# A change to a kernel

A Trainium2 kernel in raw Bass for eight cores. Each change is traced through the code before it is run; then its result is given, and at the end why.

## The inputs

From the reference program:

~~~python
kernel_name = 'mk_seq_preln_d1_jaxref_2048_41bc7e'
def setup_inputs(seed: int = 0):
    np.random.seed(seed)
    _w = jnp.asarray
    def _L0_attn_setup():
        import jax, jax.numpy as jnp
        import numpy as np
        B, S, DIM = (2, 2048, 2048)
        H, HD = (16, 128)
        WIN = 512
        ROPE_BASE = 10000.0
        INIT_STD = 0.02
        def _rope(x, cos, sin):
            x1 = x[..., 0::2]
            x2 = x[..., 1::2]
            c = cos[None, None]
            s = sin[None, None]
            r1 = x1 * c - x2 * s
            r2 = x1 * s + x2 * c
            return jnp.stack([r1, r2], axis=-1).reshape(x.shape)
        key = jax.random.key(seed)
        ks = jax.random.split(key, 5)
        x = jax.random.normal(ks[0], (B, S, DIM), dtype=jnp.float32)
        Wq = jax.random.normal(ks[1], (DIM, DIM), dtype=jnp.float32) * INIT_STD
        Wk = jax.random.normal(ks[2], (DIM, DIM), dtype=jnp.float32) * INIT_STD
        Wv = jax.random.normal(ks[3], (DIM, DIM), dtype=jnp.float32) * INIT_STD
        Wo = jax.random.normal(ks[4], (DIM, DIM), dtype=jnp.float32) * INIT_STD
        return {'x': x, 'Wq': Wq, 'Wk': Wk, 'Wv': Wv, 'Wo': Wo}
    _L0_attn_in = _L0_attn_setup()
    def _L0_ffn_setup():
        import jax, jax.numpy as jnp
        import numpy as np
        key = jax.random.key(seed)
        k1, k2, k3, k4, k5 = jax.random.split(key, 5)
        B, L, H, N = (2, 2048, 2048, 8192)
        x = jax.random.normal(k1, (B, L, H), dtype=jnp.float32)
        W0 = jax.random.normal(k2, (N, H), dtype=jnp.float32) * (1.0 / np.sqrt(H))
        bias0 = jax.random.normal(k3, (N,), dtype=jnp.float32) * 0.02
        W1 = jax.random.normal(k4, (H, N), dtype=jnp.float32) * (1.0 / np.sqrt(N))
        bias1 = jax.random.normal(k5, (H,), dtype=jnp.float32) * 0.02
        return {'x': x, 'W0': W0, 'bias0': bias0, 'W1': W1, 'bias1': bias1}
    _L0_ffn_in = _L0_ffn_setup()
    _d = {
        "L0_attn_x": _L0_attn_in["x"],
        "L0_attn_Wq": _L0_attn_in["Wq"],
        "L0_attn_Wk": _L0_attn_in["Wk"],
        "L0_attn_Wv": _L0_attn_in["Wv"],
        "L0_attn_Wo": _L0_attn_in["Wo"],
        "L0_ffn_W0": _L0_ffn_in["W0"],
        "L0_ffn_bias0": _L0_ffn_in["bias0"],
        "L0_ffn_W1": _L0_ffn_in["W1"],
        "L0_ffn_bias1": _L0_ffn_in["bias1"],
    }
    _x0 = _d["L0_attn_x"]
    _d["L0_attn_x"] = jax.random.normal(jax.random.fold_in(jax.random.key(seed), 1), (2, 8192, 2048), dtype=_x0.dtype)
    del _x0
    return _d
~~~

## The kernel

This version passes the check below. Parts that the changes do not touch are left out, as marked.

~~~python
import numpy as np
import ml_dtypes
from contextlib import ExitStack
import concourse.bass as bass
import concourse.mybir as mybir
from concourse.bass_utils import run_bass_kernel_spmd
F32 = mybir.dt.float32
BF16 = mybir.dt.bfloat16
U16 = mybir.dt.uint16
AF = mybir.ActivationFunctionType
OP = mybir.AluOpType
BF = ml_dtypes.bfloat16
B, S, D, H, HD, WIN = 2, 8192, 2048, 16, 128, 512
TOWN = 2048
CTX = TOWN + WIN
DFF = 8192
SCALE = float(HD) ** -0.5
NEGM = -1.0e9
EPS = 1e-5
NU = 8
NT1 = CTX // 128
NT2 = TOWN // 128
NPROJ = 28 * NU
NITEM = NPROJ + 4 * NT2
NSTEP = 32 * NU
NGRP = NSTEP // 4
WR1 = 8
WR2 = 5
NKC, NVC, NQC = 6, 6, 4
KB = 1024
def proj_items():
    items = []
    for u in range(NU):
        for b in range(5):
            items += [("K", u, b, 0), ("K", u, b, 1), ("V", u, b, 0), ("V", u, b, 1)]
            if b:
                items += [("Q", u, b, 0), ("Q", u, b, 1)]
    for t in range(NT2):
        items += [("Y", t, fc, 0) for fc in range(4)]
    return items
ITEMS = proj_items()
ITEM_AT = {it: k for k, it in enumerate(ITEMS)}
LAST_OF_BLOCK = {(u, b): max(k for k, it in enumerate(ITEMS[:NPROJ]) if it[1:3] == (u, b))
                 for u in range(NU) for b in range(5)}
ROPES = [k for k, it in enumerate(ITEMS) if it[0] in "KQ"]
ROPE_NO = {k: r for r, k in enumerate(ROPES)}
VS = [k for k, it in enumerate(ITEMS) if it[0] == "V"]
V_NO = {k: r for r, k in enumerate(VS)}
DREL = [k for k, it in enumerate(ITEMS) if it[0] != "V"]
DREL_NO = {k: r for r, k in enumerate(DREL)}
def step_of(i):
    u, r = divmod(i, 32)
    qb, r = divmod(r, 8)
    hh, qc = divmod(r, 4)
    return u, qb, hh, qc
def last_step(u, qb):
    return (u * 4 + qb) * 8 + 7
def step_slot(i):
    u, r = divmod(i, 32)
    if u == 0:
        pos = 23 + r * 23 / 32
    elif u == 1:
        pos = 46 + r * 6 / 8
    else:
        pos = 28 * u + 14 + r * 7 / 8
    return int(4 * pos)
def ln_slot(t):
    b, j = divmod(t, 4)
    return (2, 6, 10, 13)[j] if b == 1 else 16 + 24 * (b - 2) + 6 * j + 1
def plan():
    at = {}
    for i in range(NSTEP):
        h = step_slot(i)
        assert h not in at
        at[h] = i
    for d in range(4):
        at[step_slot(NSTEP - 1) + 4 * (d + 1)] = NSTEP + d
    lns = {ln_slot(t): t for t in range(4, NT1)}
    lds = {ln_slot(t) + 2: t for t in range(4, NT1)}
    ev = [("X", t) for t in range(4)]
    ev += [("LS", 0), ("LC", 0), ("X", 4), ("TB", 0), ("LS", 1), ("LT", 0), ("LC", 1), ("X", 5),
           ("LS", 2), ("LT", 1), ("LD", 0), ("LC", 2), ("X", 6), ("LS", 3), ("LT", 2), ("LD", 1),
           ("LC", 3), ("X", 7), ("LT", 3), ("LD", 2), ("LD", 3),
           ("LS", 4), ("LC", 4), ("X", 8), ("TB", 1), ("LS", 5)]
    blocks = {4 * LAST_OF_BLOCK[(u, b)] + 4: 5 * u + b for u in range(NU) for b in range(5)}
    turn = {}
    outs = {}
    lnr = {4 * (NPROJ + 4 * t + 4) + 1: t for t in range(NT2 - 1)}
    lnp = {4 * (NPROJ + 4 * t + 4) + 2 * j + 2: (t, j) for t in range(NT2 - 1) for j in range(4)}
    lt2 = []
    for h in range(4 * NITEM):
        k, q = divmod(h, 4)
        i = at.get(h)
        if q == 0 and k:
            ev.append(("RA", k - 1))
        if h in lds:
            ev.append(("LD", lds[h]))
        if i is not None:
            if i >= 7 and (i - 7) % 4 == 0:
                ev.append(("M", (i - 7) // 4))
            if i < NSTEP:
                ev.append(("S", i))
            if 1 <= i <= NSTEP:
                ev.append(("E", i - 1))
        if q == 0 and k >= 2 and ITEMS[k - 2][0] in "KQ":
            ev.append(("RD", k - 2))
        if q == 0 and k and ITEMS[k - 1][0] == "Y":
            ev.append(("RD", k - 1))
            if ITEMS[k - 1][2] == 3:
                ev.append(("LA", ITEMS[k - 1][1]))
        if i is not None:
            if 2 <= i <= NSTEP + 1:
                ev.append(("N", i - 2))
            if 3 <= i <= NSTEP + 2:
                turn[h + 1] = i - 3
            if i >= 7 and (i - 7) % 4 == 0:
                outs[h + 1] = (i - 7) // 4
        if h in lns:
            t = lns[h]
            ev.append(("LT", t))
            if t + 1 < NT1:
                ev.append(("LC", t + 1))
            if t + 2 < NT1:
                ev.append(("LS", t + 2))
            if t + 5 < NT1:
                ev.append(("X", t + 5))
            if t + 1 == NT1 - 1:
                ev.append(("MSK", 0))
        if h in blocks and blocks[h] + 2 < 5 * NU:
            ev.append(("TB", blocks[h] + 2))
        ev.append(("P", k, q))
        if h in turn:
            ev.append(("T", turn[h]))
        if h in outs:
            ev.append(("O", outs[h]))
        if h in lnr:
            ev.append(("LR", lnr[h]))
        if h in lnp:
            ev.append(("LP",) + lnp[h])
        if ITEMS[k][0] == "Y" and q == 3:
            w = k - NPROJ
            if w % 4 == 1 and w >= 5:
                lt2.append(("T2", (w - 5) // 4, 0))
            if w % 4 == 2 and w >= 6:
                lt2.append(("T2", (w - 6) // 4, 1))
        if lt2 and h not in turn and h - 1 not in turn:
            ev.append(lt2.pop(0))
    ev += lt2
    ev += [("RD", NITEM - 1), ("LA", NT2 - 1)] + [("LR", NT2 - 1)] + [("LP", NT2 - 1, j) for j in range(4)]
    ev += [("F1", 0, 0), ("T2", NT2 - 1, 0),
           ("F1", 0, 1), ("T2", NT2 - 1, 1)]
    ev += [("F1", 0, n) for n in range(2, 64)]
    ev += [("F2", 0, fc) for fc in range(4)]
    ev += [("F1", 1, n) for n in range(64)]
    ev += [("F2", 1, fc) for fc in range(4)]
    return ev
PLAN = plan()
T_USE = {}
for _e in PLAN:
    if _e[0] in ("T", "T2"):
        T_USE[_e] = len(T_USE)
def evicted(k):
    if ITEMS[k][0] == "V":
        return "sVev", V_NO[k] + 1
    return "sDrel", DREL_NO[k] + 1
def f2_order():
    order = [(t, n) for t in range(8) for n in range(8)]
    order += [(t, n) for n in range(8, 56) for t in range(8)]
    order += [(t, n) for t in range(8) for n in range(56, 64)]
    return order
F2_ORDER = f2_order()
def f2_piece_end(fc_no, q):
    if q >= 14:
        return "sF2", 8 * fc_no + 8
    return "sW1", 13 * fc_no + max(q, 1)
def ring2(j):
    half, r = divmod(j, 128)
    if r < 64:
        return half, "w0", r, 0
    return half, "w1", (r - 64) // 16, (r - 64) % 16
def ring2_end(j):
    half, kind, a, q = ring2(j)
    if kind == "w0":
        return "sF1", 64 * half + a + 1
    return f2_piece_end(4 * half + a, q)
def build_nc():
    nc = bass.Bass("TRN2", target_bir_lowering=False, dynamic_dma_scratch_size=16384)
    def dram_in(name, shape, dtype=F32):
        return nc.dram_tensor(name, shape, dtype, kind="ExternalInput").ap()
# ... lines 190 to 200 left out
    o_sp = nc.dram_tensor("o_sp", [4, 128, 8192], BF16, kind="Internal").ap()
    y_sp = nc.dram_tensor("y_sp", [TOWN, D], F32, kind="Internal").ap()
    l2_sp = nc.dram_tensor("l2_sp", [2, 128, 8, 2048], BF16, kind="Internal").ap()
    out = nc.dram_tensor("out", [TOWN, D], F32, kind="ExternalOutput").ap()
    base = (nc.sbuf_base + 63) // 64 * 64
    def sb(name, cols, dtype, kb):
        return nc.alloc_sbuf_tensor_at(name, [128, cols], dtype, offset=base + int(kb * KB))
    ln1T = [sb(f"ln1T{b}", 8192, BF16, 16 * b) for b in range(5)]
    wr = [sb(f"wr{j}", 2048, BF16, 80 + 4 * j) for j in range(WR1)]
# ... lines 210 to 235 left out
    idm = sb("idm_s", 128, BF16, 204)
# ... lines 237 to 248 left out
    with ctx:
        e = ctx.enter_context
        psA = e(nc.psum_tensor("psA", [128, 1024], F32))
        psB = e(nc.psum_tensor("psB", [128, 1024], F32))
        psS = e(nc.psum_tensor("psS", [128, 1024], F32))
        psTO = e(nc.psum_tensor("psTO", [128, 1024], F32))
        wide = [psA, psB, psS, psTO]
        psS16 = psS.bitcast(BF16)
        psT16 = psTO.bitcast(BF16)
        def bank(n):
            return wide[n // 2][:, (n % 2) * 512:(n % 2) * 512 + 512]
        names = (["sIdm", "sEps", "sB0", "sMsk", "sHal", "sHm", "sSt", "sAl", "sLn", "sLT", "sLda", "sLdb",
# ... lines 261 to 263 left out
                 + [f"sX{j}" for j in range(4)] + [f"sTab{j}" for j in range(2)]
                 + [f"sWr{j}" for j in range(WR1)] + [f"sWf{j}" for j in range(WR2)]
                 + [f"sWo{j}" for j in range(4)] + [f"sOst{j}" for j in range(2)]
                 + [f"sOT{j}" for j in range(2)] + [f"sXy{j}" for j in range(3)]
                 + [f"sYst{j}" for j in range(3)] + [f"sL2s{j}" for j in range(2)]
                 + [f"sYb{j}" for j in range(8)] + [f"sOut{j}" for j in range(8)])
        sem = {n: e(nc.semaphore(n)) for n in names}
        def chunk_end(u, b):
            return last_step(u, min(b, 3))
        with nc.Block() as blk:
            @blk.gpsimd
            def _(p):
                for j in range(6 * NU):
                    u, r = divmod(j, 6)
                    if 1 <= j <= 7:
                        p.wait_ge(sem["sSt"], (2, 3, 3, 5, 6, 14, 14)[j - 1])
                    if j >= WR1:
                        uo, ro = divmod(j - WR1, 6)
                        kind = ("K", "K", "V", "V", "Q", "Q")[ro]
                        which = (0, 1, 1, 1, 0, 1)[ro]
                        p.wait_ge(sem["sP"], ITEM_AT[(kind, uo, 4, which)] + 1)
                    p.dma_start(wr[j % WR1][:], wqkv[j, :, :]).then_inc(sem[f"sWr{j % WR1}"], 16)
                for fc in range(4):
                    p.wait_ge(sem["sP"], LAST_OF_BLOCK[(NU - 1, fc)] + 1)
                    for q in range(4):
                        p.dma_start(wo[fc][:, q * 2048:(q + 1) * 2048],
                                    wo_r[4 * fc + q, :, :]).then_inc(sem[f"sWo{fc}"], 16)
                p.wait_ge(sem["sO"], NGRP)
                for j in range(256):
                    half, kind, a, q = ring2(j)
                    if j < WR2:
                        p.wait_ge(sem["sP"], NPROJ + 24 + 8 * j)
                    else:
                        name, value = ring2_end(j - WR2)
                        p.wait_ge(sem[name], value)
                    src = w0_r[a, :, :] if kind == "w0" else w1_r[16 * a + q, :, :]
                    p.dma_start(wf[j % WR2][:], src).then_inc(sem[f"sWf{j % WR2}"], 16)
            @blk.sync
            def _(s):
                s.dma_start(idm[:], idm_in).then_inc(sem["sIdm"], 16)
                yload = [0]
                def ost_done(grp):
                    for j in range(2):
                        n = (grp - j) // 2 + 1
                        if n > 0:
                            s.wait_ge(sem[f"sOst{j}"], 16 * n)
                def load_yb(ei):
                    half, r = divmod(ei, 32)
                    fc, t = divmod(r, 8)
                    if ei >= 8:
                        s.wait_ge(sem[f"sOut{t}"], 16 * (ei // 8))
                    row = (half * 8 + t) * 128
                    s.dma_start(yb[t][:], y_sp[row:row + 128, fc * 512:(fc + 1) * 512]
                                ).then_inc(sem[f"sYb{t}"], 16)
                for ev in PLAN:
                    if ev[0] == "X":
                        t = ev[1]
                        if t >= 4:
                            s.wait_ge(sem["sLn"], t - 3)
                        s.dma_start(xb[t % 4][:], x_ctx[t * 128:(t + 1) * 128, :]
                                    ).then_inc(sem[f"sX{t % 4}"], 16)
                    elif ev[0] == "TB":
                        n = ev[1]
                        if n >= 2:
                            uo, bo = divmod(n - 2, 5)
                            lastk = max(k for k in ROPES if k <= LAST_OF_BLOCK[(uo, bo)])
                            s.wait_ge(sem["sKQ"], ROPE_NO[lastk] + 1)
                        s.dma_start(tab[n % 2][:], tab_in[n % 5, :, :]
                                    ).then_inc(sem[f"sTab{n % 2}"], 16)
                    elif ev[0] == "MSK":
                        s.wait_ge(sem["sLn"], NT1 - 1)
                        s.dma_start(msk[:], msk_in).then_inc(sem["sMsk"], 16)
                        s.dma_start(hal[:], hal_in).then_inc(sem["sHal"], 16)
# ... lines 337 to 348 left out
                    elif ev[0] == "P" and ev[2] == 0:
                        k = ev[1]
                        w = k - NPROJ
                        if w == -4:
                            s.wait_ge(sem["sP"], LAST_OF_BLOCK[(NU - 2, 4)] + 1)
                            s.dma_start(yt[0][:], x_ctx[WIN:WIN + 128, :]
                                        ).then_inc(sem["sXy0"], 16)
                        if w == -2:
                            s.wait_ge(sem["sP"], ITEM_AT[("K", NU - 1, 4, 1)] + 1)
                            s.dma_start(yt[1][:], x_ctx[WIN + 128:WIN + 256, :]
                                        ).then_inc(sem["sXy1"], 16)
                        if w == 1:
                            s.wait_ge(sem["sP"], NPROJ)
                            s.dma_start(yt[2][:], x_ctx[WIN + 256:WIN + 384, :]
                                        ).then_inc(sem["sXy2"], 16)
# ... lines 364 to 366 left out
                        if w == 18:
                            ost_done(4 * (8 * (NU - 1)) // 4 + 5)
                            s.wait_ge(sem["sP"], NPROJ + 16)
                            s.dma_start(oT[0][:], o_sp[2, :, :]).then_inc(sem["sOT0"], 16)
                        if w == 34:
                            ost_done(NGRP - 1)
                            s.wait_ge(sem["sP"], NPROJ + 32)
                            s.dma_start(oT[1][:], o_sp[3, :, :]).then_inc(sem["sOT1"], 16)
                        if w == 46:
# ... lines 376 to 397 left out
                    elif ev[0] == "F1":
                        if ev[1:] == (0, 60):
                            s.wait_ge(sem["sTc"], len(T_USE))
                            for j in range(3):
                                s.wait_ge(sem[f"sYst{j}"], 16 * ((NT2 - 1 - j) // 3 + 1))
# ... lines 403 to 418 left out
                        if 4 * half + fc < 7:
                            for t in range(8):
                                load_yb(32 * half + 8 * fc + 8 + t)
                for t in range(8):
                    s.wait_ge(sem[f"sOut{t}"], 16 * 8)
            @blk.tensor
            def _(tn):
                tn.wait_ge(sem["sIdm"], 16)
                for ev in PLAN:
                    if ev[0] == "LT":
                        t = ev[1]
                        tn.wait_ge(sem["sLn"], t + 1)
                        if t >= 2:
                            tn.wait_ge(sem["sLda"], t - 1)
                        if t >= 4:
                            tn.wait_ge(sem["sLdb"], t - 3)
                        pt = (psS16, psT16)[t % 2]
                        for ic in range(16):
                            ins = tn.transpose(pt[:, ic * 128:(ic + 1) * 128],
                                               lnb[t % 2][:, ic * 128:(ic + 1) * 128], idm[:])
                        ins.then_inc(sem["sLT"], 1)
                    elif ev[0] == "P":
                        k, q = ev[1:]
                        kind, u, b, x = ITEMS[k]
                        pb = bank(k % 4)
                        if q == 0:
                            if k >= 4:
                                name, value = evicted(k - 4)
                                tn.wait_ge(sem[name], value)
                            if kind in "KVQ":
                                if u == 0 and kind == "K" and x == 0:
                                    tn.wait_ge(sem["sLda"], 4 * (b + 1))
                                    tn.wait_ge(sem["sLdb"], 4 * b + 2)
                                if (kind == "K" and b == 0) or (kind == "Q" and b == 1):
                                    j = 6 * u + x + (4 if kind == "Q" else 0)
                                    tn.wait_ge(sem[f"sWr{j % WR1}"], 16 * (j // WR1 + 1))
                                if kind == "V" and b == 0 and x == 0:
                                    for j in (6 * u + 2, 6 * u + 3):
                                        tn.wait_ge(sem[f"sWr{j % WR1}"], 16 * (j // WR1 + 1))
                            else:
                                if u == 0:
                                    tn.wait_ge(sem[f"sWo{b}"], 64)
                                if u % 4 == 0 and b == 0:
                                    tn.wait_ge(sem[f"sOT{(u // 4) % 2}"], 16 * (u // 8 + 1))
                        if kind in "KQ":
                            w = wr[(6 * u + x + (4 if kind == "Q" else 0)) % WR1]
                            for i in range(4 * q, 4 * q + 4):
                                ins = tn.matmul(pb, w[:, i * 128:(i + 1) * 128],
                                                ln1T[b][:, i * 512:(i + 1) * 512],
                                                start=(i == 0), stop=(i == 15))
                        elif kind == "V":
                            half, i0 = q // 2, q % 2 * 8
                            tt = 2 * x + half
                            pv = pb[:, half * 256:half * 256 + 256]
                            w = wr[(6 * u + 2 + i0 // 8) % WR1]
                            for i in range(i0, i0 + 8):
                                ins = tn.matmul(pv, ln1T[b][:, i * 512 + tt * 128:
                                                            i * 512 + (tt + 1) * 128],
                                                w[:, (i % 8) * 256:(i % 8 + 1) * 256],
                                                start=(i == 0), stop=(i == 15))
                        else:
                            ob = oT[(u // 4) % 2]
                            for h in range(4 * q, 4 * q + 4):
                                ins = tn.matmul(pb, ob[:, h * 512 + (u % 4) * 128:
                                                       h * 512 + (u % 4 + 1) * 128],
                                                wo[b][:, h * 512:(h + 1) * 512],
                                                start=(h == 0), stop=(h == 15))
                        if q == 3:
                            ins.then_inc(sem["sP"], 1)
                    elif ev[0] == "S":
                        i = ev[1]
                        u, qb, hh, qc = step_of(i)
                        if hh == 0 and qc == 0:
                            lastk = ITEM_AT[("Q", u, qb + 1, 1)]
                            tn.wait_ge(sem["sKQ"], ROPE_NO[lastk] + 1)
                        if i:
                            tn.wait_ge(sem["sTtr"], i)
                        else:
                            tn.wait_ge(sem["sLda"], NT1)
                            tn.wait_ge(sem["sLdb"], NT1 - 2)
                        qt = qc_[(4 * u + qb) % NQC][:, hh * 512 + qc * 128:hh * 512 + (qc + 1) * 128]
                        k0 = kc[(5 * u + qb) % NKC]
                        k1 = kc[(5 * u + qb + 1) % NKC]
                        n0 = 512 - qc * 128
                        cuts = sorted({0, n0, 512, 640})
                        for lo, hi in zip(cuts[:-1], cuts[1:]):
                            kt, c0 = (k0, hh * 512 + qc * 128) if lo < n0 else (k1, hh * 512 - n0)
                            ins = tn.matmul(psS[:, lo:hi], qt, kt[:, c0 + lo:c0 + hi],
                                            start=True, stop=True)
                        ins.then_inc(sem["sS"], 1)
                    elif ev[0] == "T":
                        i = ev[1]
# ... lines 511 to 514 left out
                        for j in range(4):
                            ins = tn.transpose(psT16[:, j * 128:(j + 1) * 128],
                                               pex[i % 4][:, j * 128:(j + 1) * 128], idm[:])
                        ins.then_inc(sem["sT"], 1)
                    elif ev[0] == "O":
                        gi = ev[1]
                        u, qb, hh, _q = step_of(4 * gi)
                        tn.wait_ge(sem["sTri"], gi + 1)
                        tn.wait_ge(sem["sVev"], V_NO[ITEM_AT[("V", u, qb + 1, 1)]] + 1)
                        if gi:
                            tn.wait_ge(sem["sOe"], gi)
                        for n, jc in enumerate((3, 4, 0, 1, 2, 5, 6, 7)):
# ... lines 527 to 536 left out
                            ins = tn.matmul(psTO[:, 512 + lo * 128:512 + (hi + 1) * 128], vt, src,
                                            start=(n == 0), stop=(n == 7))
                        ins.then_inc(sem["sO"], 1)
                    elif ev[0] == "T2":
                        t, r = ev[1:]
# ... lines 542 to 544 left out
                        for jj in range(8):
                            ic = 8 * r + jj
                            ins = tn.transpose(psT16[:, jj * 128:(jj + 1) * 128],
                                               ln2b[t % 2][:, ic * 128:(ic + 1) * 128], idm[:])
                        ins.then_inc(sem["sT"], 1)
                    elif ev[0] == "F1":
                        half, n = ev[1:]
# ... lines 552 to 565 left out
                        for i in range(16):
                            for c in range(2):
                                ins = tn.matmul(pp[:, c * 512:(c + 1) * 512],
                                                wf[j % WR2][:, i * 128:(i + 1) * 128],
                                                lv[:, 4 * c:4 * c + 4, i, :],
                                                start=(i == 0), stop=(i == 15))
                        ins.then_inc(sem["sF1"], 1)
                    elif ev[0] == "F2":
                        half, fc = ev[1:]
# ... lines 575 to 577 left out
                        for t, n in F2_ORDER:
# ... lines 579 to 600 left out
                            if n == 63:
                                ins.then_inc(sem["sF2"], 1)
                            elif t == 7 and n % 4 == 3 and 7 <= n < 56:
                                ins.then_inc(sem["sW1"], 1)
            @blk.scalar
            def _(sc):
                al = [0]
                sc.wait_ge(sem["sEps"], 1)
                sc.activation(rstdl[:, 3:4], eps_t[:], AF.Ln, bias=eps_t[:])
                def rstd_chain(t, done):
                    j = t % 4
                    sc.wait_ge(sem[done[0]], done[1])
                    sc.activation(rstdl[:, j:j + 1], aggr[:, 2 * j + 1:2 * j + 2], AF.Ln,
                                  bias=eps_t[:]).then_inc(sem["sAl"], 1)
                    al[0] += 1
                    sc.wait_ge(sem["sAl"], al[0])
                    sc.activation(rstd[:, j:j + 1], rstdl[:, j:j + 1], AF.Exp,
                                  scale=-0.5).then_inc(sem["sAl"], 1)
                    al[0] += 1
                    sc.wait_ge(sem["sAl"], al[0])
                    sc.activation(nmr[:, j:j + 1], nmean[:, j:j + 1], AF.Identity,
                                  scale=rstd[:, j:j + 1]).then_inc(sem["sAl"], 1)
                    al[0] += 1
                def normalise(t, dst, src):
                    j = t % 4
                    return sc.activation(dst, src, AF.Identity, scale=rstd[:, j:j + 1],
                                         bias=nmr[:, j:j + 1])
                for ev in PLAN:
                    if ev[0] == "LC":
                        t = ev[1]
                        rstd_chain(t, ("sSt", t + 1))
                        sc.wait_ge(sem["sAl"], al[0])
                        if t >= 2:
                            sc.wait_ge(sem["sLT"], t - 1)
                        normalise(t, lnb[t % 2][:], xb[t % 4][:]).then_inc(sem["sLn"], 1)
                    elif ev[0] == "LD":
                        t = ev[1]
                        sc.wait_ge(sem["sLT"], t + 1)
                        dst = ln1T[t // 4][:].rearrange("p (i s) -> p i s", i=16)[
                            :, 8:16, (t % 4) * 128:(t % 4 + 1) * 128]
                        pt = (psS16, psT16)[t % 2]
                        if t >= 2:
                            sc.copy(dst, pt[:, 1024:2048].rearrange("p (i s) -> p i s", i=8)
                                    ).then_inc(sem["sLdb"], 1)
                    elif ev[0] == "RA":
                        k = ev[1]
                        kind, u, b, x = ITEMS[k]
                        pb = bank(k % 4)
                        if kind == "Y":
                            continue
                        sc.wait_ge(sem["sP"], k + 1)
                        if kind in "KQ":
                            r = ROPE_NO[k]
                            if r >= 2:
                                sc.wait_ge(sem["sRp"], r - 1)
                            pr = wide[(k % 4) // 2]
                            c0 = (k % 2) * 512
                            sc.copy(e2[r % 2][0:64, :], pr[64:128, c0:c0 + 512])
                            sc.copy(e2[r % 2][64:128, :], pr[0:64, c0:c0 + 512]
                                    ).then_inc(sem["sE2"], 1)
                        else:
                            c = 5 * u + b
                            if c >= NVC:
                                uo, bo = divmod(c - NVC, 5)
                                sc.wait_ge(sem["sO"], chunk_end(uo, bo) // 4 + 1)
                            sc.copy(vc[c % NVC][:, x * 512:(x + 1) * 512], pb
# ... lines 667 to 684 left out
                    elif ev[0] == "O":
                        gi = ev[1]
                        sc.wait_ge(sem["sO"], gi + 1)
                        if gi >= 2:
                            sc.wait_ge(sem[f"sOst{gi % 2}"], 16 * (gi // 2))
                        sc.copy(ost[gi % 2][:], psTO[:, 512:1024]).then_inc(sem["sOe"], 1)
                    elif ev[0] == "LR":
                        t = ev[1]
# ... lines 693 to 696 left out
                        sc.wait_ge(sem["sAl"], nmr_at)
# ... lines 698 to 714 left out
            def _(v):
                v.memset(eps_t[:], EPS).then_inc(sem["sEps"], 1)
                nst = [0]
                for ev in PLAN:
                    if ev[0] == "LS":
# ... lines 720 to 723 left out
                        for q in range(4):
                            ins = v.bn_stats(stats[:, so + 6 * q:so + 6 * q + 6],
                                             xb[j][:, q * 512:(q + 1) * 512])
                        ins.then_inc(sem["sRec"], 1)
                        nst[0] += 1
                        v.wait_ge(sem["sRec"], nst[0])
                        v.bn_aggr(aggr[:, 2 * j:2 * j + 2], stats[:, so:so + 24]
                                  ).then_inc(sem["sRec"], 1)
                        nst[0] += 1
                        v.wait_ge(sem["sRec"], nst[0])
                        v.tensor_scalar(nmean[:, j:j + 1], aggr[:, 2 * j:2 * j + 1], -1.0, None,
                                        OP.mult).then_inc(sem["sSt"], 1)
                    elif ev[0] == "LD":
                        t = ev[1]
                        ni = 16 if t < 2 else 8
                        v.wait_ge(sem["sLT"], t + 1)
                        dst = ln1T[t // 4][:].rearrange("p (i s) -> p i s", i=16)[
                            :, 0:ni, (t % 4) * 128:(t % 4 + 1) * 128]
                        pt = (psS16, psT16)[t % 2]
                        v.tensor_copy(dst, pt[:, 0:ni * 128].rearrange("p (i s) -> p i s", i=ni)
                                      ).then_inc(sem["sLda"], 1)
                    elif ev[0] == "RD":
                        k = ev[1]
                        kind, u, b, x = ITEMS[k]
                        pb = bank(k % 4)
                        if kind in "KQ":
                            r = ROPE_NO[k]
                            n = 5 * u + b
# ... lines 752 to 771 left out
                        elif kind == "Y":
                            t, fc = u, b
                            j = t % 3
                            if fc == 0:
                                v.wait_ge(sem[f"sXy{j}"], 16 * (t // 3 + 1))
                            v.wait_ge(sem["sP"], k + 1)
                            yc = yt[j][:, fc * 512:(fc + 1) * 512]
                            v.tensor_tensor(yc, pb, yc, OP.add).then_inc(sem["sDrel"], 1)
                            v.wait_ge(sem["sDrel"], DREL_NO[k] + 1)
                            so = (t % 2) * 24
# ... lines 782 to 789 left out
                                  ).then_inc(sem["sRec"], 1)
                        nst[0] += 1
                        v.wait_ge(sem["sRec"], nst[0])
                        v.tensor_scalar(nmean[:, j:j + 1], aggr[:, 2 * j:2 * j + 1], -1.0, None,
                                        OP.mult).then_inc(sem["sYs"], 1)
                    elif ev[0] == "S":
                        i = ev[1]
                        u, qb, hh, qc = step_of(i)
                        if i == 0:
                            v.wait_ge(sem["sMsk"], 16)
                            v.wait_ge(sem["sHal"], 16)
                            v.wait_ge(sem["sLn"], NT1)
                        if i >= 2:
                            v.wait_ge(sem["sE"], i - 1)
# ... lines 804 to 809 left out
                        v.copy_predicated(psS[:, 0:128], msk[:, 0:128].bitcast(U16),
                                          psS[:, 512:640]).then_inc(sem["sMka"], 1)
                        v.wait_ge(sem["sMka"], i + 1)
                        v.tensor_scalar(sneg[i % 2][:], psS[:, 0:512], -SCALE, 3.0e38,
# ... lines 814 to 828 left out
                        v.reciprocal(rec[:, c:c + 1], sums[:, c:c + 1]).then_inc(sem["sRec"], 1)
                        nst[0] += 1
                        v.wait_ge(sem["sRec"], nst[0])
# ... lines 832 to 855 left out
    return nc
def _host_prep(inputs):
    x = np.asarray(inputs["L0_attn_x"], dtype=np.float32)
    wq = np.asarray(inputs["L0_attn_Wq"], dtype=np.float32)
# ... lines 860 to 866 left out
    perm = np.concatenate([
        h * HD + np.concatenate([np.arange(0, HD, 2), np.arange(1, HD, 2)])
        for h in range(H)])
    def by_head(w):
        return w.T[:, perm].reshape(16, 128, H, HD).transpose(2, 1, 0, 3).reshape(NU, 2, 128, 2048)
    wv_r = wv.T.reshape(2, 8, 128, NU, 256).transpose(3, 0, 2, 1, 4).reshape(NU, 2, 128, 2048)
# ... lines 873 to 882 left out
    idm = np.eye(128, dtype=BF)
    p = np.arange(128)[:, None]
    w = np.arange(128)[None, :]
    msk = np.ascontiguousarray(np.concatenate([w <= p, p > w, p <= w], axis=1).astype(BF))
    def per_core_inputs(core):
        q = core % 4
        b = core // 4
# ... lines 890 to 908 left out
    return [per_core_inputs(c) for c in range(8)]
def kernel(**inputs):
    in_maps = _host_prep(inputs)
    nc = build_nc()
    res = run_bass_kernel_spmd(nc, in_maps, core_ids=list(range(8)))
    x = np.asarray(inputs["L0_attn_x"])
    full = np.empty((B, S, D), dtype=np.float32)
    for c in range(8):
        b, q = c // 4, c % 4
        full[b, q * TOWN:(q + 1) * TOWN, :] = res.results[c]["out"]
    return full
~~~

## The check

Each version is built for the chip and then run in the instruction-level simulator with its race detector on. The run must end, and the outputs must be finite and agree with the reference within bounds. A version can fail by a data race, a semaphore race, a deadlock, NaN or inf, wrong values, a read of memory that it has not written, or a refusal by the build. The simulator fills memory that was never written with NaN and refuses most reads of bytes that still belong to an earlier tile.

## Change 1, to the kernel above

~~~diff
--- before.py
+++ after.py
@@ -64,9 +64,48 @@
     else:
         pos = 28 * u + 14 + r * 7 / 8
     return int(4 * pos)
-def ln_slot(t):
-    b, j = divmod(t, 4)
-    return (2, 6, 10, 13)[j] if b == 1 else 16 + 24 * (b - 2) + 6 * j + 1
+def tiles_of_block(b, turns):
+    k0, k1, v0 = (ITEM_AT[(kind, 0, b, x)] for kind, x in (("K", 0), ("K", 1), ("V", 0)))
+    ev = []
+    for j in range(4):
+        ev += [("P", k0, j), ("P", k1, j)] + turns[j]
+        ev += [("P", v0 + j // 2, 2 * (j % 2)), ("P", v0 + j // 2, 2 * (j % 2) + 1)]
+        if j == 1:
+            ev.append(("RA", v0))
+    return ev
+def prologue():
+    def p(k, qs=range(4)):
+        return [("P", k, q) for q in qs]
+    def turn(t):
+        ev = [("LT", t), ("LD", t)]
+        if t + 1 < NT1:
+            ev.append(("LC", t + 1))
+        if t + 2 < NT1:
+            ev.append(("LS", t + 2))
+        return ev
+    ev = [("X", t) for t in range(4)] + [("TB", 0)] + [("X", t) for t in range(4, 8)]
+    ev += [("TB", 1), ("X", 8), ("X", 9), ("TB", 2)] + [("X", t) for t in range(10, 14)]
+    ev += [("TB", 3)] + [("X", t) for t in range(14, 18)] + [("TB", 4), ("X", 18), ("X", 19),
+                                                            ("MSK", 0)]
+    ev += [("LS", 0), ("LC", 0), ("LS", 1), ("LT", 0), ("WU", 20, 1), ("LC", 1), ("LD", 0),
+           ("LS", 2), ("LT", 1), ("WU", 28, 2), ("LC", 2), ("LD", 1), ("LS", 3), ("LT", 2),
+           ("WU", 28, 3), ("LC", 3), ("LD", 2), ("LT", 3), ("LD", 3)]
+    ev += p(0) + [("RA", 0)] + p(1) + [("RA", 1), ("RD", 0)]
+    ev += p(2, (0, 1)) + p(3, (0, 1)) + [("RD", 1), ("LS", 4)] + p(2, (2, 3)) + [("RA", 2)]
+    ev += [("LC", 4), ("LS", 5)] + p(3, (2, 3)) + [("RA", 3), ("WU", 44, 4)] + turn(4)
+    ev += tiles_of_block(1, [[("WU", 8, 5)] + turn(5), [("WU", 8, 6)] + turn(6),
+                             [("WU", 8, 7), ("LT", 7), ("LD", 7), ("LS", 8)], []])
+    ev += [("RA", 4), ("RD", 4), ("RA", 5), ("RD", 5), ("LC", 8), ("LS", 9), ("RA", 7)]
+    ev += p(8) + turn(8) + [("RA", 8)] + p(9) + [("RD", 8), ("RA", 9), ("RD", 9)]
+    ev += tiles_of_block(2, [turn(9), turn(10), turn(11), turn(12)])
+    ev += [("RA", 10), ("RD", 10), ("RA", 11), ("RD", 11), ("RA", 13)]
+    ev += p(14) + [("RA", 14)] + p(15, (0,)) + turn(13) + p(15, (1, 2, 3))
+    ev += [("RD", 14), ("RA", 15), ("RD", 15)]
+    ev += tiles_of_block(3, [turn(14), turn(15), turn(16), turn(17)])
+    ev += [("RA", 16), ("RD", 16), ("RA", 17), ("RD", 17), ("RA", 19)]
+    ev += p(20, (0, 1)) + turn(18) + p(20, (2, 3)) + [("RA", 20)] + p(21, (0,)) + turn(19)
+    ev += p(21, (1, 2, 3))
+    return ev
 def plan():
     at = {}
     for i in range(NSTEP):
@@ -75,26 +114,18 @@
         at[h] = i
     for d in range(4):
         at[step_slot(NSTEP - 1) + 4 * (d + 1)] = NSTEP + d
-    lns = {ln_slot(t): t for t in range(4, NT1)}
-    lds = {ln_slot(t) + 2: t for t in range(4, NT1)}
-    ev = [("X", t) for t in range(4)]
-    ev += [("LS", 0), ("LC", 0), ("X", 4), ("TB", 0), ("LS", 1), ("LT", 0), ("LC", 1), ("X", 5),
-           ("LS", 2), ("LT", 1), ("LD", 0), ("LC", 2), ("X", 6), ("LS", 3), ("LT", 2), ("LD", 1),
-           ("LC", 3), ("X", 7), ("LT", 3), ("LD", 2), ("LD", 3),
-           ("LS", 4), ("LC", 4), ("X", 8), ("TB", 1), ("LS", 5)]
+    ev = prologue()
     blocks = {4 * LAST_OF_BLOCK[(u, b)] + 4: 5 * u + b for u in range(NU) for b in range(5)}
     turn = {}
     outs = {}
     lnr = {4 * (NPROJ + 4 * t + 4) + 1: t for t in range(NT2 - 1)}
     lnp = {4 * (NPROJ + 4 * t + 4) + 2 * j + 2: (t, j) for t in range(NT2 - 1) for j in range(4)}
     lt2 = []
-    for h in range(4 * NITEM):
+    for h in range(88, 4 * NITEM):
         k, q = divmod(h, 4)
         i = at.get(h)
         if q == 0 and k:
             ev.append(("RA", k - 1))
-        if h in lds:
-            ev.append(("LD", lds[h]))
         if i is not None:
             if i >= 7 and (i - 7) % 4 == 0:
                 ev.append(("M", (i - 7) // 4))
@@ -115,17 +146,6 @@
                 turn[h + 1] = i - 3
             if i >= 7 and (i - 7) % 4 == 0:
                 outs[h + 1] = (i - 7) // 4
-        if h in lns:
-            t = lns[h]
-            ev.append(("LT", t))
-            if t + 1 < NT1:
-                ev.append(("LC", t + 1))
-            if t + 2 < NT1:
-                ev.append(("LS", t + 2))
-            if t + 5 < NT1:
-                ev.append(("X", t + 5))
-            if t + 1 == NT1 - 1:
-                ev.append(("MSK", 0))
         if h in blocks and blocks[h] + 2 < 5 * NU:
             ev.append(("TB", blocks[h] + 2))
         ev.append(("P", k, q))
@@ -156,9 +176,12 @@
     return ev
 PLAN = plan()
 T_USE = {}
+P_DONE = {}
 for _e in PLAN:
     if _e[0] in ("T", "T2"):
         T_USE[_e] = len(T_USE)
+    if _e[0] == "P" and _e[2] == 3:
+        P_DONE[_e[1]] = len(P_DONE) + 1
 def evicted(k):
     if ITEMS[k][0] == "V":
         return "sVev", V_NO[k] + 1
@@ -275,8 +298,12 @@
             def _(p):
                 for j in range(6 * NU):
                     u, r = divmod(j, 6)
-                    if 1 <= j <= 7:
-                        p.wait_ge(sem["sSt"], (2, 3, 3, 5, 6, 14, 14)[j - 1])
+                    if j == 0:
+                        p.wait_ge(sem["sX2"], 16)
+                    if j == 4:
+                        p.wait_ge(sem["sX2"], 32)
+                    if j in (6, 7):
+                        p.wait_ge(sem["sSt"], 12 + j)
                     if j >= WR1:
                         uo, ro = divmod(j - WR1, 6)
                         kind = ("K", "K", "V", "V", "Q", "Q")[ro]
@@ -320,6 +347,8 @@
                         t = ev[1]
                         if t >= 4:
                             s.wait_ge(sem["sLn"], t - 3)
+                        if t in (4, 8):
+                            s.wait_ge(sem[f"sWr{t // 2}"], 16)
                         s.dma_start(xb[t % 4][:], x_ctx[t * 128:(t + 1) * 128, :]
                                     ).then_inc(sem[f"sX{t % 4}"], 16)
                     elif ev[0] == "TB":
@@ -425,13 +454,20 @@
             def _(tn):
                 tn.wait_ge(sem["sIdm"], 16)
                 for ev in PLAN:
-                    if ev[0] == "LT":
+                    if ev[0] == "WU":
+                        t = ev[2]
+                        if t >= 2:
+                            tn.wait_ge(sem["sLda"], t - 1)
+                        for _j in range(ev[1]):
+                            tn.matmul((psS, psTO)[t % 2][:, 0:128], idm[:], idm[:],
+                                      start=True, stop=True)
+                    elif ev[0] == "LT":
                         t = ev[1]
                         tn.wait_ge(sem["sLn"], t + 1)
                         if t >= 2:
                             tn.wait_ge(sem["sLda"], t - 1)
-                        if t >= 4:
-                            tn.wait_ge(sem["sLdb"], t - 3)
+                        if t >= 10:
+                            tn.wait_ge(sem["sLdb"], t - 9)
                         pt = (psS16, psT16)[t % 2]
                         for ic in range(16):
                             ins = tn.transpose(pt[:, ic * 128:(ic + 1) * 128],
@@ -441,33 +477,49 @@
                         k, q = ev[1:]
                         kind, u, b, x = ITEMS[k]
                         pb = bank(k % 4)
+                        by_tile = u == 0 and 1 <= b <= 3 and kind in "KV"
+                        if by_tile and kind == "K" and x == 0:
+                            t = 4 * b + q
+                            tn.wait_ge(sem["sLda"], t + 1)
+                            if t >= 8:
+                                tn.wait_ge(sem["sLdb"], t - 7)
+                        if kind == "V" and u == 0 and b == 0 and q == 2 and x == 0:
+                            tn.wait_ge(sem["sWr3"], 16)
                         if q == 0:
                             if k >= 4:
                                 name, value = evicted(k - 4)
                                 tn.wait_ge(sem[name], value)
                             if kind in "KVQ":
-                                if u == 0 and kind == "K" and x == 0:
+                                if u == 0 and kind == "K" and x == 0 and not by_tile:
                                     tn.wait_ge(sem["sLda"], 4 * (b + 1))
-                                    tn.wait_ge(sem["sLdb"], 4 * b + 2)
+                                    if b:
+                                        tn.wait_ge(sem["sLdb"], 4 * b - 4)
                                 if (kind == "K" and b == 0) or (kind == "Q" and b == 1):
                                     j = 6 * u + x + (4 if kind == "Q" else 0)
                                     tn.wait_ge(sem[f"sWr{j % WR1}"], 16 * (j // WR1 + 1))
                                 if kind == "V" and b == 0 and x == 0:
-                                    for j in (6 * u + 2, 6 * u + 3):
+                                    for j in (6 * u + 2, 6 * u + 3)[:2 if u else 1]:
                                         tn.wait_ge(sem[f"sWr{j % WR1}"], 16 * (j // WR1 + 1))
                             else:
                                 if u == 0:
                                     tn.wait_ge(sem[f"sWo{b}"], 64)
                                 if u % 4 == 0 and b == 0:
                                     tn.wait_ge(sem[f"sOT{(u // 4) % 2}"], 16 * (u // 8 + 1))
-                        if kind in "KQ":
+                        if kind == "K" and by_tile:
+                            w = wr[x]
+                            for i in range(16):
+                                ins = tn.matmul(pb[:, q * 128:(q + 1) * 128],
+                                                w[:, i * 128:(i + 1) * 128],
+                                                ln1T[b][:, i * 512 + q * 128:i * 512 + (q + 1) * 128],
+                                                start=(i == 0), stop=(i == 15))
+                        elif kind in "KQ":
                             w = wr[(6 * u + x + (4 if kind == "Q" else 0)) % WR1]
                             for i in range(4 * q, 4 * q + 4):
                                 ins = tn.matmul(pb, w[:, i * 128:(i + 1) * 128],
                                                 ln1T[b][:, i * 512:(i + 1) * 512],
                                                 start=(i == 0), stop=(i == 15))
                         elif kind == "V":
-                            half, i0 = q // 2, q % 2 * 8
+                            half, i0 = (q % 2, q // 2 * 8) if u == b == 0 else (q // 2, q % 2 * 8)
                             tt = 2 * x + half
                             pv = pb[:, half * 256:half * 256 + 256]
                             w = wr[(6 * u + 2 + i0 // 8) % WR1]
@@ -475,7 +527,8 @@
                                 ins = tn.matmul(pv, ln1T[b][:, i * 512 + tt * 128:
                                                             i * 512 + (tt + 1) * 128],
                                                 w[:, (i % 8) * 256:(i % 8 + 1) * 256],
-                                                start=(i == 0), stop=(i == 15))
+                                                start=(i == 0 and (half == 0 or u + b > 0)),
+                                                stop=(i == 15 and (half == 1 or u + b > 0)))
                         else:
                             ob = oT[(u // 4) % 2]
                             for h in range(4 * q, 4 * q + 4):
@@ -495,7 +548,7 @@
                             tn.wait_ge(sem["sTtr"], i)
                         else:
                             tn.wait_ge(sem["sLda"], NT1)
-                            tn.wait_ge(sem["sLdb"], NT1 - 2)
+                            tn.wait_ge(sem["sLdb"], NT1 - 8)
                         qt = qc_[(4 * u + qb) % NQC][:, hh * 512 + qc * 128:hh * 512 + (qc + 1) * 128]
                         k0 = kc[(5 * u + qb) % NKC]
                         k1 = kc[(5 * u + qb + 1) % NKC]
@@ -635,20 +688,21 @@
                         normalise(t, lnb[t % 2][:], xb[t % 4][:]).then_inc(sem["sLn"], 1)
                     elif ev[0] == "LD":
                         t = ev[1]
+                        if t < 8:
+                            continue
                         sc.wait_ge(sem["sLT"], t + 1)
                         dst = ln1T[t // 4][:].rearrange("p (i s) -> p i s", i=16)[
                             :, 8:16, (t % 4) * 128:(t % 4 + 1) * 128]
                         pt = (psS16, psT16)[t % 2]
-                        if t >= 2:
-                            sc.copy(dst, pt[:, 1024:2048].rearrange("p (i s) -> p i s", i=8)
-                                    ).then_inc(sem["sLdb"], 1)
+                        sc.copy(dst, pt[:, 1024:2048].rearrange("p (i s) -> p i s", i=8)
+                                ).then_inc(sem["sLdb"], 1)
                     elif ev[0] == "RA":
                         k = ev[1]
                         kind, u, b, x = ITEMS[k]
                         pb = bank(k % 4)
                         if kind == "Y":
                             continue
-                        sc.wait_ge(sem["sP"], k + 1)
+                        sc.wait_ge(sem["sP"], P_DONE[k])
                         if kind in "KQ":
                             r = ROPE_NO[k]
                             if r >= 2:
@@ -735,7 +789,7 @@
                                         OP.mult).then_inc(sem["sSt"], 1)
                     elif ev[0] == "LD":
                         t = ev[1]
-                        ni = 16 if t < 2 else 8
+                        ni = 16 if t < 8 else 8
                         v.wait_ge(sem["sLT"], t + 1)
                         dst = ln1T[t // 4][:].rearrange("p (i s) -> p i s", i=16)[
                             :, 0:ni, (t % 4) * 128:(t % 4 + 1) * 128]
~~~

### Trace

1. Hunk by hunk.
- `ln_slot` goes; `tiles_of_block`, `prologue` and its inner `turn` arrive: they list X, TB, MSK, LS, LC, WU, LT, LD, P, RA and RD for tiles 0..19 and items 0..21.
- `plan` starts from `prologue()`, and its loop from h=88; the lns/lds insertions go.
- `P_DONE` numbers the items by finishing order.
- gpsimd: weights 0..3 follow sX2≥16, 4 and 5 follow sX2≥32, 6 and 7 follow sSt≥18 and ≥19.
- sync: X4 waits sWr2, X8 waits sWr4.
- tensor: WU matmuls into psS/psTO; the sLdb thresholds shift; K goes by tile for u=0, b=1..3; V of block 0 is interleaved by halves.
- scalar: LD only for t≥8; RA waits P_DONE. vector: LD copies 16 chunks for t<8.

2. Does the gpsimd/sync cross-wait close a cycle? j=0 needs X2, which waits for nothing. X4 needs `sem["sWr2"]` 16, from j=2 after X2. j=4 needs X6, which needs sLn≥3, from X0..X2 only. X8 needs sWr4, after X6. No cycle. j=6 needs sSt≥18, and LS17 does not depend on wr[6], whose first reader is item 28.

3. Can sync stick at a table? TB2 precedes X10 and waits sKQ≥2 (RD 1), which the plan places before LS4. TB3 precedes X14 and waits sKQ≥6 (RD 9), placed before block 2; LS14 comes later, in `turn(12)`. TB4 precedes X18 and waits sKQ≥10 (RD 15), before block 3. The main loop resumes at h=88, where blocks[88]=3 gives TB5: none lost, none repeated.

4. PSUM slots of the transposes. LT t writes psS or psTO by t%2. LT 9 reuses LD 7's, covered by `tn.wait_ge(sem["sLda"], t - 1)`. LT 10 reuses LD 8's, sLda≥9 and sLdb≥1; scalar's first LD is t=8, so 1 is right. LT 19 waits sLdb≥10, which is LD 17. WU 2 waits sLda≥1 (LD 0) and WU 7 sLda≥6 (LD 5), by then both whole copies on vector. WU operands are idm, loaded before the loop's first event. Sound.

5. Do the block 0 halves keep their partial sums? q=0: half 0, i 0..7, start at i=0; q=1: half 1, no start; q=2,3: i 8..15. The Trainium skill says a first_mm matmul clears bits over the whole 2 KiB bank on the written quadrants, and later matmuls overwrite clear elements. Half 1's i=0 therefore overwrites, its i=1 adds, and half 0 is not cleared again. sWr3 is waited for at q=2, x=0, before wr[3] is read. Closed.

6. K by tile: column group q runs all 16 i before the next group in that bank, so a start that clears bits leaves finished data intact. For b=2, q=0: t=8, sLda≥9, sLdb≥1. V pieces: j=0 gives tt=0, j=1 tt=1, j=2 tt=2, j=3 tt=3, each behind K x=0 of the same tile on the same queue. Finishing order in block 1 is 6,4,5,7, so P_DONE[6]=5, [4]=6, [5]=7, [7]=8, which RA uses. RD's own waits are left out. evicted counts stay monotone: RA of V runs 2,3,6,7; RD runs 0,1,4,5,8,9.

7. Now the layer-norm events, counted by hand. Written out: LS 0,1,2,3 with LC 0..3; then `("LS", 4)`, `("LC", 4), ("LS", 5)`; `turn(4)` gives LC5, LS6. In `tiles_of_block(1, ...)`: `turn(5)` gives LC6, LS7; `turn(6)` gives LC7, LS8. The third list is `[("WU", 8, 7), ("LT", 7), ("LD", 7), ("LS", 8)]`: LS8 again. After it come `("LC", 8), ("LS", 9)`, then `turn(8)` with LC9, LS10. So is LS8 emitted twice? `turn(6)` has t+2=8<20, so yes.

8. What does the second LS8 do? The printed LS body has no test for repetition; it runs bn_stats, `v.bn_aggr(aggr[:, 2 * j:2 * j + 2], ...)` and the nmean write, with sSt +1. The part between (four lines) is left out; the printed body still writes. sSt is 9 after the first LS8, 10 after the second, 11 after LS9: one ahead from there on.

9. LC8 calls `rstd_chain(t, ("sSt", t + 1))`, waiting sSt≥9, which the first LS8 meets. Scalar then reads aggr column 1 and nmean column 0. The second LS8 writes aggr columns 0,1 and nmean column 0 on vector. Is there another edge? Before LC8 scalar passes RA5 (sP≥7), which through PE implies sLda≥8, i.e. LD 7 on vector. The second LS8 follows LD 7 there, so that edge stops just short of it. In the other direction the printed lines of LS show no wait on scalar. Write against read stays unordered.

10. LC9 waits sSt≥10, already met by the second LS8, before LS9. Vector order is LS8, LS8, RD4, RD5, LS9. Before LC9 scalar passes LC8, RA7 and LD8 (sLT≥9); PE before LT8 ran item 8, which waited sDrel≥3, that is RD4. RD5 and LS9 lie after that. So the Ln over `aggr[:, 2 * j + 1:...]` with j=1 and the nmean read have no order after LS9's writes to the same columns; stale tile-5 statistics are possible. LC10 waits sSt≥11, met by LS9, and so on to LC19.

11. A further exposure: X12 refills xb[0] on sLn≥9, from LC8; the second LS8's bn_stats read of xb[0] has no such edge. All these increments come from one engine in order, so the count is plainly offset rather than met by rival increments. It only adds, so no wait starves.

12. Weighing: the waits in steps 2 to 6 close, the build sees legal operands, and nothing hangs. The repeated LS8 is certain in the plan and leaves aggr and nmean accessed by vector and scalar with nothing between. Wrong values could follow from stale statistics, but the race detector should report the unordered accesses first. Forecast: a data race on the layer-norm statistics around tiles 8 and 9.

Verdict before the run: it fails with a data race (chance of passing: 4 in 100).

### Result

The version failed with a data race.

~~~text
RaceCondition: Single-core race (core 0)
WRITE(aggr_194) without proper synchronization with prior op READ(aggr_194) which is Activation instruction #45, but this WRITE is only synchronized with Activation instructions through #39.
Prior Instruction I-20947 : ACT Activation out=[dt.float32@rstdl_196_set:[[4, 128], [1, 1]]] in=[dt.float32@aggr_194_set+1:[[8, 128], [1, 1]], dt.float32@eps_t_192_set:[[1, 128], [1, 1]], 1, 0] func=ActivationFunctionType.Ln  update:S[sAl]++1
Current Instruction I-24006 : DVE BNStatsAggregate out=[dt.float32@aggr_194_set:[[8, 128], [1, 2]]] in=[dt.float32@stats_193_set:[[48, 128], [1, 24]]]  update:S[sRec]++1
~~~

## Trying a fix

Steps 7 to 9 found it. ACT #45 is LC8's Ln reading aggr column 1; the DVE BNStatsAggregate is the repeated LS8, ordered behind LC7's normalise, #39, through LD 7. A repair must leave one LS8; `turn(6)` already supplies it in sequence, so the listed copy goes.

~~~diff
--- before.py
+++ after.py
@@ -95,5 +95,5 @@
     ev += [("LC", 4), ("LS", 5)] + p(3, (2, 3)) + [("RA", 3), ("WU", 44, 4)] + turn(4)
     ev += tiles_of_block(1, [[("WU", 8, 5)] + turn(5), [("WU", 8, 6)] + turn(6),
-                             [("WU", 8, 7), ("LT", 7), ("LD", 7), ("LS", 8)], []])
+                             [("WU", 8, 7), ("LT", 7), ("LD", 7)], []])
     ev += [("RA", 4), ("RD", 4), ("RA", 5), ("RD", 5), ("LC", 8), ("LS", 9), ("RA", 7)]
     ev += p(8) + turn(8) + [("RA", 8)] + p(9) + [("RD", 8), ("RA", 9), ("RD", 9)]
~~~

Each LS now occurs once, so sSt reaches t + 1 exactly at LS t, for LC and for the gpsimd waits of 18 and 19. The remaining LS8 follows X8, which waits sLn≥5, past LC4's reads of the same columns. LC8 and LS9 keep their order. The risk is a second fault hidden behind this one, in the left-out RD lines or the block 0 halves; the printed waits for both close. Chance of passing: 86 in 100.

The patched version passed the check.

The run confirms that one `LS` 8 suffices; the patched version was not run on a chip. The patch cures the fault, gives up nothing the change set out to do, and no other event of the printed prologue is listed twice. "The remaining LS8 follows X8" is likely, since LS's load wait is left out. "the printed waits for both close" is false for the rope RD, whose waits are left out.

## Why change 1 failed

Deciding rule, from the message: a write must be ordered after an earlier read of the same bytes by another engine. The Trainium skill says that engines synchronise only through semaphores.

Before the change each LS stood once in the plan. The load of tile t + 4 waits for LC t's normalise, and LS t + 4 likely waits for that load in the left-out lines. A second LS of the same tile has no load of its own to wait for.

On a chip the rewrite itself normally stores the same values. But sSt stays one ahead, so LC 9 may read tile 5's statistics before `LS 9` writes: harm, timing dependent, not run.

The trace in hindsight. The forecast was right. Step 7 decided it by expanding each `turn` and finding `LS 8` twice; step 9 named the accesses that the message reports, and its remark that the edge through `LD 7` stops just short holds. The result settles the doubt about the left-out lines of LS: they hold no wait that orders the write after LC 8. Steps 10 and 11 (LC 9 on sSt≥10, X12 against the second bn_stats) are not named by the message and were not run alone; the patched version has neither, since both spring from the deleted event. Step 6 left RD's waits open; the patched version, which keeps those lines, raised no report there.

To carry over. When a formula-driven schedule is rewritten as hand-placed event lists, expand every helper and check that each producer event occurs exactly once, since consumers here wait on a running count of those events.
